# A change to a kernel

A Trainium2 kernel in Tile. Each change is traced through the code before it is run; then its result is given, and at the end why.

## The inputs

The reference program's inputs, by name, type and shape:

~~~text
x: float32 [16, 112, 256]
ctx_1024: float32 [16, 375, 256]
L0_xattn_Wq: float32 [256, 256]
L0_xattn_bq: float32 [256]
L0_xattn_Wk: float32 [256, 256]
L0_xattn_bk: float32 [256]
L0_xattn_Wv: float32 [256, 256]
L0_xattn_bv: float32 [256]
L0_ffn_w_router: float32 [256, 8]
L0_ffn_w_gating: float32 [256, 8]
L0_ffn_w_gate: float32 [8, 256, 1024]
L0_ffn_w_up: float32 [8, 256, 1024]
L0_ffn_w_down: float32 [8, 1024, 256]
~~~

## The kernel

This version passes the check below. Parts that the changes do not touch are left out, as marked.

~~~python
from contextlib import ExitStack
import concourse.bass as bass
import concourse.tile as tile
from concourse import mybir
from concourse.masks import make_identity
from concourse._compat import with_exitstack
F32 = mybir.dt.float32
FR = mybir.dt.float32r
AF = mybir.ActivationFunctionType
ALU = mybir.AluOpType
ET = mybir.EngineType
AX = mybir.AxisListType
PSUM = bass.MemoryType.PSUM
X_A11, X_A12, X_A22, X_S1, X_S2, X_S3, X_S4 = range(7)
# ... lines 15 to 24 left out
class Line:
# ... lines 26 to 30 left out
        self.uses = {}
# ... lines 32 to 34 left out
    def op(self, eng, cost, pri, emit, reads=(), writes=(), new=(), waits=(), kb=0, port=False):
        n = len(self.ops)
        if not isinstance(eng, tuple):
            eng, cost, go = (eng,), (cost,), emit
            emit = lambda e: go()
        deps = set()
        for k in reads:
            deps.update(self.writers[k])
        for k in waits:
            deps.update(self.uses[k])
        writes = tuple(writes) + tuple(x[1] for x in new)
        for k in tuple(reads) + writes:
            self.uses.setdefault(k, []).append(n)
        for k in writes:
            self.writers.setdefault(k, []).append(n)
        self.ops.append((eng, cost, pri, emit, deps, tuple(new), kb, port or eng == ("POOL",)))
        return n
    def run(self):
        ops = self.ops
        end, on, free = {}, {}, {}
        left = set(range(len(ops)))
        line = []
# ... lines 57 to 75 left out
        while left:
            ready = {}
            for n in left:
                engs, costs, pri, emit, deps, new, kb, port = ops[n]
# ... lines 80 to 107 left out
            kb, new, port = ops[n][6], ops[n][5], ops[n][7]
# ... lines 109 to 120 left out
        for at, n in sorted(line):
            ops[n][3](on[n])
        self.on = on
# ... lines 124 to 142 left out
):
    nc = tc.nc
    P = 128
    B, TQ, D = x.shape
    TK = cx.shape[1]
    E, _, FF = w_gate.shape
    KC = D // P
    NJ = FF // (2 * P)
    NT = B * TQ
    KT = 125
    NK = TK // KT
    G = 4
    GT = G * TQ
    NH = 2
    HT = NT // NH
    HB = B // NH
    N = HT // 2
    NTT = HT // P
    SCALE = 1.0 / 16.0
    EPS = 1e-5
    out_f = out.rearrange("b t d -> (b t) d")
    cpool = ctx.enter_context(tc.tile_pool(name="const", bufs=1))
    fpool = ctx.enter_context(tc.tile_pool(name="ffn", bufs=2))
    spool = ctx.enter_context(tc.tile_pool(name="small", bufs=3))
    pspool = ctx.enter_context(tc.tile_pool(name="ps", bufs=1, space=PSUM))
    ctx.enter_context(tc.manual_schedule(engines={ET.PE, ET.DVE, ET.Activation, ET.Pool}))
    V, GP = nc.vector, nc.gpsimd
    PASSES = ((0, 0), (0, 1), (1, 0))
    def f(t):
        return t.bitcast(F32)
    def psum(tag, name):
        return pspool.tile([P, 512], F32, tag=tag, name=name)
# ... lines 175 to 182 left out
    def buf(tag, shape, name, dtype=F32):
        if tag in AHEAD:
            fpool.tile([P, AHEAD.pop(tag)], F32, tag=f"ahead_{tag}", name=f"ahead_{tag}", bufs=1)
        return fpool.tile(shape, dtype, tag=tag, name=name, bufs=BUFS[tag])
# ... lines 187 to 193 left out
    warm = cpool.tile([P, G], F32, name="warm")
    ones = cpool.tile([1, P], F32, name="ones")
    nc.vector.memset(ones, 1.0)
    xs_hi = [[cpool.tile([P, N], FR, name=f"xs_hi{h}{i}") for i in range(7)] for h in range(NH)]
    xs_lo = [[cpool.tile([P, N], FR, name=f"xs_lo{h}{i}") for i in range(7)] for h in range(NH)]
    pairs = [(h, b, min(2, NTT - 2 * b)) for h in range(NH) for b in range((NTT + 1) // 2)]
    accs = {(h, b): cpool.tile([P, n, D], F32, name=f"acc{h}{b}") for h, b, n in pairs}
    acc = [accs[h, b][:, i, :] for h, b, n in pairs for i in range(n)]
    cw = cpool.tile([P, NT // P, E], F32, name="cw")
    r_sb = cpool.tile([P, KC], F32, name="r_sb")
# ... lines 204 to 219 stand in the diff
    wT = buf("d", [P, 2, KC, D], "wT")
    wv_b = buf("d", [P, 2, KC, D], "wv_b", FR)
    wv_hi, wv_lo = wv_b[:, 0], wv_b[:, 1]
    mix = buf("d", [P, 4, D], "mix")
# ... lines 224 to 236 stand in the diff
        }[i]
        nc.vector.tensor_tensor(o, u, v, op=op)
# ... lines 239 to 245 stand in the diff
        nc.gpsimd.tensor_sub(xs_lo[h][i][:, c0:c1], block_x(h, i, c0, c1), f(xs_hi[h][i][:, c0:c1]))
    steps = [(e, h, j, m) for e in range(E) for h in range(NH) for j in range(NJ) for m in range(2)]
    PER = 2 * NJ
    NW = E * PER
    wts = {}
# ... lines 251 to 254 left out
    def load_raw(k):
        e, i = divmod(k, PER)
        j, m = divmod(i, 2)
        fs = slice(2 * j * P, (2 * j + 2) * P)
        raw = buf("raw", [P, 4, P], f"raw{k}")
# ... lines 260 to 264 left out
    def load_rawd(q):
        e, j = divmod(q, NJ)
        fs = slice(2 * j * P, (2 * j + 2) * P)
        rawds[q] = buf("rawd", [P, 2, D], f"rawd{q}")
        nc.sync.dma_start(rawds[q], w_down[e, fs, :].rearrange("(s p) d -> p s d", p=P))
    def load_t(k):
        b12, b11, b22, b21 = (raws[k][:, i, :] for i in range(4))
        tt = buf("tt", [P, 4, P], f"tt{k}")
        t1, t2, t3, t4 = (tt[:, i, :] for i in range(4))
        nc.gpsimd.tensor_sub(t1, b12, b11)
        nc.gpsimd.tensor_sub(t3, b22, b12)
        nc.gpsimd.tensor_sub(t2, b22, t1)
        nc.gpsimd.tensor_sub(t4, b21, t2)
        tts[k] = tt
    def wparts(k):
        return ((slice(0, 3), raws[k][:, 1:4]), (slice(3, 7), tts[k]))
    def load_hi(k, part):
        if k not in wts:
            t = buf("w", [P, 2, 7, P], f"w{k}", FR)
            wts[k] = (t[:, 0], t[:, 1])
        d, w = wparts(k)[part]
        nc.scalar.copy(wts[k][0][:, d], w)
    def load_lo(k, *parts):
        for part in parts or (0, 1):
            d, w = wparts(k)[part]
            nc.gpsimd.tensor_sub(wts[k][1][:, d], w, f(wts[k][0][:, d]))
    def load_d(q, *parts):
        for part in parts or (0, 1):
            if part == 0:
                t = buf("d", [P, 2, 2, D], f"wd{q}", FR)
                wds[q] = (t[:, 0], t[:, 1])
                nc.scalar.copy(t[:, 0], rawds[q])
            else:
                nc.gpsimd.tensor_sub(wds[q][1], rawds[q], f(wds[q][0]))
# ... lines 299 to 305 stand in the diff
            if i < EARLY:
                continue
            n = i - 2
            if i > EARLY:
                plan(n - 2, "raw", k)
        else:
            n = 2 * PER * (e - 1) + PER + (2, 4, 6, 7, 8, 10, 12, 13)[i]
            plan(n - 2, "raw", k)
        if k > EARLY:
            plan(n - 1, "t", k)
        plan(n, "hi", k)
        plan(n + 1, "lo", k)
    for q in range(E * NJ):
# ... lines 319 to 325 stand in the diff
        for k in todo.pop((n, what), ()):
            {"raw": load_raw, "rawd": load_rawd, "t": load_t, "lo": load_lo, "d": load_d,
             "hi": load_hi}[what](k, *more)
    downs = []
    banks = {}
    done = {}
    def down_group():
        n, h, q, fi, t, hs, first, last = downs.pop(0)
        e = q // NJ
# ... lines 335 to 338 left out
        if opening:
            gather(t // 2)
            bk_[t // 2] = psum(f"D{t // 2}", f"pd{h}_{e}_{t // 2}")
        pd = bk_[t // 2][:, (t % 2) * D : (t % 2 + 1) * D]
# ... lines 343 to 350 left out
    def gather(bank, some=False):
# ... lines 352 to 366 left out
    def prod(n, ps, i, start, stop):
        e, h, j, m = steps[n]
        w_ = wts[e * PER + 2 * j + m]
        xi, wi = PROD[i]
        for s, (w, a) in enumerate(PASSES):
            nc.tensor.matmul(
                ps, w_[w][:, wi, :], (xs_hi, xs_lo)[a][h][xi],
                start=(start and s == 0), stop=(stop and s == 2), skip_group_check=True,
            )
    KEEP = 7
    def unwritten(d):
        n, _, _, fi, t = d[:5]
        halves = ((0,), (0, 1), (1,))[(t > 2) + (t > 3)]
        return n == newest[0] and any(f"hlo{T}{1 - fi}" in carry for T in halves)
    newest = [None]
    owed = [0]
    def fill(k, old_only=False):
        owed[0] += k
        while owed[0] and len(downs) > KEEP and not unwritten(downs[0]) and not (
            old_only and downs[0][0] == newest[0]
        ):
            down_group()
            owed[0] -= 1
        if len(downs) <= KEEP:
            owed[0] = 0
    sg = {}
    def tmp(tag, n):
        return buf(tag, [P, N], f"{tag}_{n}")
    def silu(n, blk, src, own=True):
        s = src if own else tmp("s", f"{n}s{blk[0]}")
        nc.scalar.activation(s, src, AF.Silu)
        sg[blk] = s
    carry = {}
    def finish(*names):
        for name in names:
            if name in carry:
                carry.pop(name)()
    def parts(hid, blk):
        T, F = blk
        return [t[:, T * N : (T + 1) * N] for t in hid[F]]
    def keep_hidden(hid, blk):
        hi, lo = parts(hid, blk)
        s = sg[blk]
        nc.scalar.copy(hi, s)
        carry["hlo%d%d" % blk] = lambda: nc.vector.tensor_sub(lo, s, f(hi))
    waiting = []
    def offer(n=1):
        while n and waiting:
            try:
                next(waiting[0])
                n -= 1
            except StopIteration:
                waiting.pop(0)
    def begin(n):
        for what in ("lo", "raw", "rawd", "t"):
            due(n, what)
        hi_now = todo.pop((n, "hi"), ())
        def hi(part):
            for k in hi_now:
                load_hi(k, part)
        hid = None
        if n % 2:
            hid = [
                (buf("hhi", [P, HT], f"hhi{n}_{F}", FR), buf("hlo", [P, HT], f"hlo{n}_{F}", FR)) for F in range(2)
            ]
        return hi, hid
    def leave(hid, blk):
        hi, lo = parts(hid, blk)
        s = sg[blk]
        carry["hhi%d%d" % blk] = lambda: nc.scalar.copy(hi, s)
# ... lines 437 to 479 stand in the diff
        hi, hid = begin(n)
        pa, pb, pc = (psum(t, f"p{t}{n}")[:, :N] for t in "ABC")
        if up:
            gather(2)
            gather(3)
        offer()
        prod(n, pa, 1, True, False)
        nc.scalar.copy(pb, pa)
        offer()
        prod(n, pc, 5, True, False)
        p5 = tmp("v1", f"{n}p5")
        nc.scalar.copy(p5, pc)
        finish("fourth")
# ... lines 493 to 509 stand in the diff
            hide((0, 0), pa)
            hi(1)
# ... lines 512 to 521 stand in the diff
        offer()
        prod(n, pe, 7, False, False)
        if up:
            keep_hidden(hid, (0, 0))
        else:
            silu(n, (0, 1), c12)
        c22 = tmp("s", f"{n}c22")
        nc.vector.tensor_add(c22, p5, pe)
        offer()
        if up:
            hide((0, 1), c12)
# ... lines 533 to 544 left out
        def fourth():
            prod(n, pe, 4, False, True)
            if up:
                hide((1, 0), pe)
                leave(hid, (1, 0))
            else:
                silu(n, (1, 0), pe, False)
        carry["fourth"] = fourth
    def queue_downs(n, hid):
        e, h, j, m = steps[n]
        order = [(0, t) for t in range(3)] + [(1, t) for t in range(NTT)] + [(0, t) for t in range(3, NTT)]
        if n == len(steps) - 1:
            order = [(F, t) for t in (0, 2, 4, 1, 3, 5, 6) for F in range(2)]
        seen = set()
        for F, t in order:
            last = j == NJ - 1 and t in seen
            seen.add(t)
# ... lines 562 to 568 stand in the diff
    banks_of = {}
    def copy_on(e, out, src):
        if e == "ACT":
            nc.scalar.copy(out, src)
        else:
            nc.vector.tensor_copy(out, src)
    EITHER = ("ACT", "DVE")
    def bank(key, shape):
        if key not in banks_of:
            name = "_".join(str(x) for x in key)
            banks_of[key] = psum(line.home[key], f"ps_{name}")
        return shaped(banks_of[key], shape)
    def own(bufs, key):
        return bufs[line.home[key] % len(bufs)]
    def many(name, *shape):
        return cpool.tile([P, *shape], F32, name=name)
    stx, mvx = many("stx", B, nc.vector.BN_STATS_DIM), many("mvx", B, nc.vector.BN_AGGR_DIM)
    st1, mv1 = many("st1", B, nc.vector.BN_STATS_DIM), many("mv1", B, nc.vector.BN_AGGR_DIM)
    rsx, nmx, rs1, nm1, cs = (many(n, B) for n in ("rsx", "nmx", "rs1", "nm1", "cs"))
    low, total = (many(n, B) for n in ("low", "total"))
    def load(pri, kb, emit, key, new=(), queue="SP"):
        op(queue, 0.45, pri, emit, writes=(key,), new=new, kb=kb)
    def row(queue, t, v):
        queue.dma_start(t[:1], v.rearrange("(o d) -> o d", o=1))
    def weight(queue, t, w):
        queue.dma_start(t, w.rearrange("(c p) d -> p c d", p=P))
# ... lines 595 to 613 stand in the diff
    def ctx_loaded(b):
        op("SP", 0.85, b - 3.5, lambda: load_ctx(b), new=(("ctx", ("ctx", b)),), kb=375)
    WARM = 7
    def idle():
        t = psum("A", "idle")
        for _ in range(WARM):
            nc.tensor.matmul(t, zero[:, :P], zero, start=True, stop=True)
    op("PE", 0.43 * WARM + 1.2, -50, idle)
    x_loaded(0)
    load(-19, 256, lambda: weight(nc.scalar, wn[:, 0], Wq), "wn0", queue="ACT")
    load(-18, 256, lambda: weight(nc.sync, wn[:, 1], Wk), "wn1")
    load(-17, 1, lambda: row(nc.scalar, b_b[:, 0], bq), "bq0", queue="ACT")
    load(-17, 1, lambda: row(nc.scalar, b_b[:, 1], bk), "bk0", queue="ACT")
    load(-17, 1, lambda: row(nc.scalar, bv_b, bv), "bv0", queue="ACT")
    op("ACT", 1.5, -16, lambda: nc.scalar.activation(warm, nhalf, AF.Exp), writes=("exp",))
    ctx_loaded(0)
    ctx_loaded(1)
    load(-1.9, 256, lambda: weight(nc.sync, wv, Wv), "wv")
# ... lines 632 to 638 stand in the diff
        op("PE", 0.45, pri, lambda: nc.tensor.matmul(bank(k, [P, D]), ones, t[:1], start=True, stop=True),
           reads=(name + "0",), new=(("bank", k),))
        op("ACT", 0.38, pri, lambda: nc.scalar.copy(t, bank(k, [P, D])), reads=(k,), writes=(name,))
    spread("bk", b_b[:, 1], -15)
    spread("bq", b_b[:, 0], -14)
    spread("bv", bv_b, -13)
    def turn_bias():
        for j in range(KC):
            nc.tensor.transpose(bank(("bkb",), [P, D])[:, j * P : (j + 1) * P], b_b[:, 1, j * P : (j + 1) * P], ident)
    op("PE", 0.22, -12, turn_bias, reads=("bk",), new=(("bank", ("bkb",)),))
    op("ACT", 0.38, -5, lambda: nc.scalar.copy(bkb.rearrange("p k q -> p (k q)"), bank(("bkb",), [P, D])),
       reads=(("bkb",),), writes=("bkb",))
# ... lines 651 to 694 left out
    op("PE", 0.87, -5, key_bias, reads=("bkb", ("wT", 0, 0), ("wT", 0, 1)), new=(("bank", ("vb",)),))
    op("DVE", 0.42, -5,
       lambda: nc.vector.tensor_scalar_mul(v_b, bank(("vb",), [P, D]), SCALE), reads=(("vb",),), writes=("v",))
    op("ACT", 0.63, 0, lambda: nc.scalar.copy(wv_hi, wv), reads=("wv",), writes=("wvh",))
    op("POOL", 1.27, 0, lambda: nc.gpsimd.tensor_sub(wv_lo, wv, f(wv_hi)), reads=("wv", "wvh"), writes=("wvb",))
    xn_t = {}
# ... lines 701 to 710 stand in the diff
            k = (g, part[0])
            for i in part:
                op("DVE", 0.62, pri, lambda i=i: stats(i), reads=("x0" if g + part[0] == 0 else ("xg", g),),
                   writes=(("st", *k),))
            op("DVE", 0.18, pri,
               lambda of=of: nc.vector.tensor_scalar_add(rsx[:TQ, of], mvx[:TQ, of, 1], EPS),
               reads=(("st", *k),), writes=(("va", *k),))
            op("POOL", 0.55 + 0.165 * (len(part) - 1), pri,
               lambda of=of, n=len(part): nc.gpsimd.tensor_tensor(
                   rsx[:TQ, of], rsx[:TQ, of], nhalf[:TQ, :n], op=ALU.pow),
               reads=(("va", *k),), writes=(("rs", *k),))
            op("DVE", 0.22, pri,
               lambda of=of: nc.vector.scalar_tensor_tensor(
                   nmx[:TQ, of], mvx[:TQ, of, 0], -1.0, rsx[:TQ, of], op0=ALU.mult, op1=ALU.mult),
               reads=(("rs", *k),), writes=[("nm", g, i) for i in part], port=True)
        def norm(i):
            if i % 2 == 0:
                xn_t[g, i // 2] = buf("tt", [TQ, 2, D], f"xn{g}_{i}")
# ... lines 729 to 740 stand in the diff
            key = ("xn", g, i // 2)
            by_dve = g == 0 and i % 2
            reads = [("nm", g, i), "x0" if g == 0 and i < 2 else ("xg", g)]
            if i % 2:
                reads.append(("xno", g, i // 2))
            elif i:
                reads.append(("xno", g, 0))
            elif g:
                reads.append(("xnd", g - 1))
            op("DVE" if by_dve else "ACT", 0.43 if by_dve else 0.55, pri, lambda i=i: norm(i), reads=reads,
               writes=((key,) if i % 2 else (("xno", g, i // 2),)) + (("xnd", g),),
# ... lines 752 to 758 stand in the diff
                nc.tensor.transpose(
                    bank(("xT", g, k), [P, GT])[:, i * TQ : (i + 1) * TQ],
                    xn_t[g, i // 2][:, i % 2, k * P : (k + 1) * P], ident[:TQ, :TQ],
                )
        for k in range(KC):
            op("PE", 0.4, pri, lambda k=k: turn(k), reads=(("xn", g, 0), ("xn", g, 1)),
               new=(("bank", ("xT", g, k)),))
            op(EITHER, (0.54, 0.6), pri, lambda e, k=k: copy_on(e, xnT_b[k], bank(("xT", g, k), [P, GT])),
               reads=(("xT", g, k),), new=((f"xnT{k}", ("xnT", g, k)),))
        def project(m):
            for k in range(KC):
                nc.tensor.matmul(
                    bank(("qk", g, m, 0), [P, GT]), m_sb[:, k, m * P : (m + 1) * P], xnT_b[k],
                    start=(k == 0), stop=(k == KC - 1),
                )
        for m in range(KC):
            op("PE", 1.51, pri, lambda m=m: project(m), reads=("m", ("xnT", g, 0), ("xnT", g, 1)),
               new=(("bank", ("qk", g, m, 0)),))
            op("ACT", 0.63, pri,
# ... lines 778 to 784 stand in the diff
                out=junk[:TQ], in0=xn_t[g, i // 2][:, i % 2, :], in1=v_b[:TQ], scale=1.0, scalar=0.0,
                op0=ALU.mult, op1=ALU.add, accum_out=cs[:TQ, b : b + 1],
            )
        for i in range(G):
            op("DVE", 0.52, pri + 0.5, lambda i=i: bias(i), reads=(("xn", g, i // 2), "v"), writes=(("c0", g),),
               port=True)
        op("DVE", 0.22, pri + 0.5,
           lambda: nc.vector.tensor_scalar(cs[:TQ, at], cs[:TQ, at], bqk_b[:TQ], None, op0=ALU.add),
           reads=(("c0", g), "bqk"), writes=(("c", g),))
    def batch(b):
        g, i = divmod(b, G)
        some = (BANKS[4:],) if b >= B - 2 else ()
        col = slice(b, b + 1)
        ct = lambda: own(ctx_b, ("ctx", b))
        ctT = lambda k: own(s_b[:6], ("ctT", b, k))[:, :TK]
        p = lambda: own(s_b[6:8], ("p", b))[:TQ, :TK]
        pT = lambda: own(s_b[8:], ("pT", b))[:KT, : NK * TQ].rearrange("p (c t) -> p c t", c=NK)
        aT = lambda: own(aT_b, ("aT", b))
        x1 = lambda: own(x1_b, ("x1", b))
# ... lines 804 to 851 left out
        op(EITHER, (0.36, 0.4), b, lambda e: copy_on(e, aT()[:, 0], bank(("aa", b), [P, KC, TQ])),
           reads=(("aa", b),), new=(("aT", ("aT", b)),))
        op("DVE", 0.41, b,
           lambda: nc.vector.tensor_sub(aT()[:, 1], bank(("aa", b), [P, KC, TQ]), f(aT()[:, 0])),
           reads=(("aa", b), ("aT", b)), writes=(("aTl", b),))
        def project():
            for k in range(KC):
                for s, (a, w) in enumerate(PASSES):
                    nc.tensor.matmul(
                        bank(("po", b), [TQ, D]), aT()[:, a, k, :], (wv_hi, wv_lo)[w][:, k, :],
                        start=(k == 0 and s == 0), stop=(k == KC - 1 and s == 2),
                    )
# ... lines 864 to 870 stand in the diff
            t0 = b * TQ
            while t0 < (b + 1) * TQ:
                tt, p0 = divmod(t0, P)
                n = min(P - p0, (b + 1) * TQ - t0)
                nc.sync.dma_start(acc[tt][p0 : p0 + n, :], x1()[t0 - b * TQ : t0 - b * TQ + n, :])
                t0 += n
        op("SP", 0.9, b - 10, keep, reads=(("x1", b),), kb=112)
        def stats():
            nc.vector.bn_stats(st1[:TQ, b, :], x1())
# ... lines 880 to 892 left out
        op("ACT", 0.2, b - 0.5,
           lambda: nc.scalar.activation(nm1[:TQ, col], nm1[:TQ, col], AF.Copy, scale=rs1[:TQ, col]),
           reads=(("rs1", b),), writes=(("nm1", b),))
        op("ACT", 0.55, b - 0.5, norm, reads=(("x1", b), ("nm1", b)), new=(("x1n", ("x1n", b)),))
# ... lines 897 to 900 left out
                )
        op("PE", 0.21, b, turn_x1, reads=(("x1n", b),), new=(("bank", ("xx", b), *some),))
        h, at = divmod(b, HB)
# ... lines 904 to 912 stand in the diff
    lmx = spool.tile([P, NTT, 2], F32, tag="lmx", name="lmx", bufs=1)
    lpr = spool.tile([P, NTT, E], F32, tag="lpr", name="lpr", bufs=1)
    lps = spool.tile([P, NTT], F32, tag="lps", name="lps", bufs=1)
    def route(h):
        key = ("lg", h)
        pri = (9.3, 21)[h]
        lg = lgs[h]
        def logits(j):
            for k in range(KC):
                nc.tensor.matmul(
                    bank(key, [P, NTT, 2 * E])[:, j, :], x1T[h][:, k, j * P : (j + 1) * P], wr[:, k, :],
                    start=(k == 0), stop=(k == KC - 1),
                )
        for j in range(NTT):
            b0, b1 = j * P // TQ, (j * P + P - 1) // TQ
            op("PE", 0.46, pri, lambda j=j: logits(j),
               reads=["wr"] + [("x1T", h * HB + b) for b in range(b0, b1 + 1)] + ([key] if j else []),
               writes=((key,) if j else ()), new=(() if j else (("bank", key, *((BANKS[4:],) if h else ())),)))
        op("ACT", 0.26, pri,
           lambda: nc.scalar.copy(lg, bank(key, [P, NTT, 2 * E]).rearrange("p j (s e) -> p j s e", s=2)),
           reads=(key,), writes=(("l", h),))
        def shift():
            nc.vector.reduce_max(lmx, lg, axis=AX.X)
            nc.vector.tensor_sub(lg, lg, lmx.unsqueeze(3).to_broadcast([P, NTT, 2, E]))
        op("DVE", 0.9, pri, shift, reads=[("l", h)] + ([("cw", 0)] if h else []), writes=(("ls", h),))
# ... lines 938 to 944 stand in the diff
        def shares():
            nc.vector.tensor_mul(lg, lg, lmx.unsqueeze(3).to_broadcast([P, NTT, 2, E]))
            nc.vector.tensor_mul(lpr, lg[:, :, 0, :], lg[:, :, 1, :])
        def rest():
# ... lines 949 to 951 left out
        def weights():
            nc.vector.tensor_mul(
# ... lines 954 to 960 stand in the diff
        op("DVE", 0.6, pri + 12, rest, reads=(("w2", h),), writes=(("w3", h),))
        op("DVE", 0.3, pri + 12, weights, reads=(("w3", h),), writes=(("cw", h),))
    def split(h, i, pri, *reads):
        op("ACT", 0.57, pri, lambda: split_hi(h, i), reads=reads, writes=(("xh", h, i),))
        op("POOL", 1.12, pri, lambda: split_lo(h, i), reads=(("xh", h, i),) + reads, writes=(("xs", h, i),))
    early = lambda h: [("x1T", h * HB + b) for b in range(HB // 2)]
    late = lambda h: [("x1T", h * HB + b) for b in range(HB // 2, HB)]
    route(0)
    for h in range(NH):
        for i in (X_A11, X_A12):
            split(h, i, (6.5, 28)[h], *early(h))
    for n, i in enumerate((X_S1, X_S2, X_S3, X_S4)):
        op("DVE", 0.63, 9.5 + 0.1 * n, lambda i=i: sum_x(0, i),
           reads=early(0) + late(0) + [("sx", k) for k in (X_S1, X_S2, X_S3, X_S4)[:n]], writes=(("sx", i),),
           port=True)
# ... lines 976 to 994 stand in the diff
        pri = 11 + k
        op("SP", 0.45, pri - 3, lambda k=k: load_raw(k), new=(("raw", ("raw", k)),), kb=256)
        op("POOL", 1.9, pri, lambda k=k: load_t(k), reads=(("raw", k), ("xnd", B // G - 1)), new=(("tt", ("t", k)),))
        for part in range(2):
            op("ACT", (0.52, 0.63)[part], pri, lambda k=k, part=part: load_hi(k, part),
               reads=(("raw", k), ("t", k)) + ((("wh", k - 1 + part),) if k + part else ()), writes=(("wh", k),),
               waits=PLACES[k])
        for part in range(2):
            op("POOL", (1.02, 1.31)[part], pri, lambda k=k, part=part: load_lo(k, part),
               reads=(("wh", k), ("raw", k), ("t", k)), writes=(("w", k),))
    op("SP", 0.45, 11, lambda: load_raw(EARLY), new=(("raw", ("raw", EARLY)),), kb=256)
    op("POOL", 1.9, 29.5, lambda: load_t(EARLY), reads=(("raw", EARLY),), new=(("tt", ("t", EARLY)),))
    op("SP", 0.45, 9, lambda: load_rawd(0), writes=("rawd",), waits=("bq", "bk"), kb=256)
    op("ACT", 0.63, 13.5, lambda: load_d(0, 0), reads=("rawd",), writes=("d0h",), waits=("wn0", "wn1"))
    op("POOL", 1.3, 13.5, lambda: load_d(0, 1), reads=("rawd", "d0h"), writes=("d0",))
    e0 = {}
    def first(tag, i, start, stop):
# ... lines 1012 to 1014 left out
    def P1(tag, i, start, stop, reads=(), fresh=False):
        key = ("first", tag)
# ... lines 1017 to 1024 left out
    def add(out, u, v, *reads, waits=()):
        def go():
            if out not in e0:
                e0[out] = tmp("s", f"0{out}")
            nc.vector.tensor_add(e0[out], e0[u], e0[v])
        op("DVE", 0.63, 30, go, reads=reads, writes=((out, len(reads), v),), waits=waits)
        return (out, len(reads), v)
    P1("A", 1, True, False, fresh=True)
    op("ACT", 0.54, 30, v1_, reads=(("first", "A"),), writes=("v1",),
       waits=[("aT", B - 2), ("aTl", B - 2)])
    P1("B", 6, True, True, fresh=True)
# ... lines 1036 to 1044 stand in the diff
    P1("B", 4, True, True, reads=(w16,))
# ... lines 1046 to 1074 stand in the diff
            piece()
            yield
# ... lines 1077 to 1083 stand in the diff
    for _ in range(3):
        down_group()
    finish("fourth", "hhi11", "hhi10", "hlo00", "hlo01", "hlo11", "hlo10")
    while downs:
# ... lines 1088 to 1090 left out
    assert not todo, todo
# ... lines 1092 to 1097 left out
def kernel(**inputs):
# ... lines 1099 to 1105 left out
    for name in _INS:
        a = _np.ascontiguousarray(inputs[name])
        arrays[f"in_{name}_dram"] = a
        args.append(
            nc.dram_tensor(
# ... lines 1111 to 1113 left out
    for i, (shape, dtype) in enumerate(_OUTS):
        dt = _mybir.dt.from_np(_np.dtype(dtype))
        args.append(nc.dram_tensor(f"out_{i}_dram", shape, dt, kind="ExternalOutput").ap())
# ... lines 1117 to 1121 left out
~~~

## The check

Each version is built for the chip and then run in the instruction-level simulator with its race detector on. The run must end, and the outputs must be finite and agree with the reference within bounds. A version can fail by a data race, a semaphore race, a deadlock, NaN or inf, wrong values, a read of memory that it has not written, or a refusal by the build. The simulator fills memory that was never written with NaN and refuses most reads of bytes that still belong to an earlier tile. Tile gives a tile its slot at its first write; tiles of one tag take their slots in the order in which the code first writes them, while other ready work may be reordered; a deadlock over slots is found when the kernel is built. The race detector takes semaphore waits and drains, with what follows from them, as order. Queue order serves between TensorE's matmuls and transposes, except in the row-tile case below; on another engine it does not order a compute instruction's write after an earlier compute instruction's read, whatever the distance. It also counts as data races, when nothing orders them, two engines on one PSUM bank and 32-partition quadrant, reads included; two matmuls from different row tiles of one tiling mode into one bank and quadrant; and two Pool instructions in which different Q7 cores both read or both write the same 16 partitions, the cores being counted from each operand's start partition. A wait on an engine's compute instruction covers its earlier compute instructions. Most reads of SBUF or PSUM bytes last written under another tensor's name are refused, padding included.

## Change 1, to the kernel above

~~~diff
--- before.py
+++ after.py
@@ -204,16 +204,21 @@
     bqk_b = cpool.tile([P, 1], F32, name="bqk_b")
     wr = cpool.tile([P, KC, 2 * E], F32, name="wr")
     WF = 2 * 7 * P
-    wide = [buf("w", [P, WF], f"wide{i}") for i in range(7)]
+    wide = [buf("w", [P, WF], f"wide{i}") for i in range(8)]
     mixed = [wide[i] for i in (3, 0, 1)]
-    xg_b = [t[:TQ, : G * D].rearrange("t (b d) -> t b d", b=G) for t in mixed]
-    qk_b = [[wide[4][:, (2 * m + i) * GT : (2 * m + i + 1) * GT] for i in range(2)] for m in range(KC)]
-    xnT_b = [wide[5][:, k * GT : (k + 1) * GT] for k in range(KC)]
-    x1_b = [wide[5][:TQ, KC * GT + i * D : KC * GT + (i + 1) * D] for i in range(3)]
-    x1T = [wide[i].rearrange("p (k t) -> p k t", k=KC) for i in (2, 6)]
-    sx = buf("w", [P, 4, N], "sx")
-    ctx_b = [buf(("hhi", "hlo")[i % 2], [KT, NK, D], f"ctx{i}") for i in range(8)]
+    ctx_t = [buf(("hhi", "hlo")[i % 2], [P, HT], f"ctx{i}") for i in range(8)]
+    ctx_b = [t[:KT, : NK * D].rearrange("p (c d) -> p c d", c=NK) for t in ctx_t]
     ctx_b += [t[:KT, G * D : G * D + NK * D].rearrange("p (c d) -> p c d", c=NK) for t in mixed]
+    xg_b = [[t[:TQ, : G * D].rearrange("t (b d) -> t b d", b=G)] for t in mixed]
+    xg_b.append([t[:TQ, : 2 * D].rearrange("t (b d) -> t b d", b=2) for t in ctx_t[5:7]])
+    qk_b = [
+        [wide[4][:, (2 * m + i) * GT : (2 * m + i + 1) * GT] for i in range(2)]
+        + [ctx_t[7][:, m * GT : (m + 1) * GT]]
+        for m in range(KC)
+    ]
+    xnT_b = [wide[6][:, k * GT : (k + 1) * GT] for k in range(KC)]
+    x1_b = [wide[6][:TQ, KC * GT + i * D : KC * GT + (i + 1) * D] for i in range(3)]
+    x1T = [wide[i].rearrange("p (k t) -> p k t", k=KC) for i in (2, 7)]
     s_b = [buf("s", [P, N], f"s{i}") for i in range(11)]
     aT_b = [buf("v1", [P, 2, KC, TQ], f"aT{i}", FR) for i in range(2)]
     wn = buf("d", [P, 2, KC, D], "wn")
@@ -224,13 +229,16 @@
     m_sb, bv_b, v_b = mix[:, :KC], mix[:, KC], mix[:, KC + 1]
     b_b = buf("rawd", [P, 2, D], "b_b")
     wv = buf("rawd", [P, KC, D], "wv")
+    sx = [[wide[5][:, k * N : (k + 1) * N] for k in range(4)]]
+    sx.append([f(t).rearrange(r)[:, k * N : (k + 1) * N] for t, r in (
+        (wv_b, "p s k d -> p (s k d)"), (mix, "p k d -> p (k d)")) for k in range(2)])
     junk = acc[-1]
     bkb = buf("y", [P, D], "bkb").rearrange("p (k q) -> p k q", k=KC)
     def blocks_of_x(h, c0, c1):
         return [x1T[h][:, k, s * N + c0 : s * N + c1] for s in range(2) for k in range(KC)]
     def sum_x(h, i, c0=0, c1=N):
         a11, a12, a21, a22 = blocks_of_x(h, c0, c1)
-        s1, s2, s3, s4 = (sx[:, k, c0:c1] for k in range(4))
+        s1, s2, s3, s4 = (sx[h][k][:, c0:c1] for k in range(4))
         o, u, v, op = {
             X_S1: (s1, a21, a22, ALU.add), X_S2: (s2, s1, a11, ALU.subtract),
             X_S3: (s3, a11, a21, ALU.subtract), X_S4: (s4, a12, s2, ALU.subtract),
@@ -239,7 +247,7 @@
     def block_x(h, i, c0, c1):
         a11, a12, a21, a22 = blocks_of_x(h, c0, c1)
         blocks = {X_A11: a11, X_A12: a12, X_A22: a22}
-        return blocks[i] if i in blocks else sx[:, i - X_S1, c0:c1]
+        return blocks[i] if i in blocks else sx[h][i - X_S1][:, c0:c1]
     def split_hi(h, i, c0=0, c1=N):
         nc.scalar.copy(xs_hi[h][i][:, c0:c1], block_x(h, i, c0, c1))
     def split_lo(h, i, c0=0, c1=N):
@@ -299,7 +307,7 @@
     todo = {}
     def plan(n, what, k):
         todo.setdefault((n, what), []).append(k)
-    EARLY = 3
+    EARLY = 6
     for k in range(NW):
         e, i = divmod(k, PER)
         if e == 0:
@@ -319,7 +327,7 @@
         e, j = divmod(q, NJ)
         if q == 0:
             continue
-        n = 2 * j + 1 if e == 0 else 2 * PER * (e - 1) + PER + 2 * j + 7
+        n = 2 * j + 2 if e == 0 else 2 * PER * (e - 1) + PER + 2 * j + 7
         plan(n - 3, "rawd", q)
         plan(n, "d", q)
     def due(n, what, *more):
@@ -437,43 +445,98 @@
         carry["hlo%d%d" % blk] = lambda: nc.vector.tensor_sub(lo, s, f(hi))
     def hide(blk, src):
         nc.vector.tensor_mul(sg[blk], sg[blk], src)
-    def second_step():
-        n = 1
+    early_ = {}
+    def early_step(n, script):
         hi, hid = begin(n)
-        pb, pc, pe = (psum(t, f"p{t}{n}")[:, :N] for t in "BCE")
-        pa = e0["pa1"]
-        offer()
-        finish("silu01")
-        prod(n, pb, 6, True, True)
-        w16 = tmp("s", f"{n}w")
-        nc.vector.tensor_add(w16, e0["v11"], pb)
-        newest[0] = n
-        offer()
-        hi(0)
-        prod(n, pc, 5, True, False)
-        prod(n, pa, 2, False, True)
-        hi(1)
-        due(n, "d")
-        prod(n, pe, 7, True, True)
-        u3 = tmp("s", f"{n}u")
-        nc.vector.tensor_add(u3, w16, pe)
-        c22 = tmp("s", f"{n}c22")
-        nc.vector.tensor_add(c22, u3, pc)
-        prod(n, pb, 4, True, True)
-        nc.vector.tensor_add(u3, u3, pb)
-        hide((0, 0), pa)
-        offer(2)
-        keep_hidden(hid, (0, 0))
-        prod(n, pc, 3, False, True)
-        nc.vector.tensor_add(w16, w16, pc)
-        hide((1, 1), c22)
-        leave(hid, (1, 1))
-        offer(2)
-        hide((1, 0), u3)
-        leave(hid, (1, 0))
-        hide((0, 1), w16)
-        leave(hid, (0, 1))
-        queue_downs(n, hid)
+        st = early_[n] = {"hid": hid}
+        if n == 1:
+            st.update(pa=e0["pa1"], pb=e0["pb1"])
+        def ps(name):
+            if name not in st:
+                tag = "D3" if name == "pa" and n == 2 else name[1].upper()
+                st[name] = psum(tag, f"p{name[1].upper()}{n}")[:, :N]
+            return st[name]
+        def new(name, tag):
+            st[name] = tmp(tag, f"{n}{name}")
+            return st[name]
+        def gated(k, blk):
+            if k == 0:
+                return e0[{(0, 0): "A", (0, 1): "c12", (1, 0): "c21", (1, 1): "c22"}[blk]]
+            return early_[k][{(0, 0): "pa", (0, 1): "c12", (1, 0): "pe", (1, 1): "c22"}[blk]]
+        for word in script.split():
+            what, _, of = word.partition(":")
+            if of:
+                k, blk = int(of[0]), tuple(int(x) for x in of[1:])
+            if what == "P1":
+                prod(n, ps("pa"), 1, True, False)
+            elif what == "P2":
+                prod(n, ps("pa"), 2, False, True)
+            elif what == "P3":
+                prod(n, ps("pc"), 3, False, True)
+                nc.vector.tensor_add(new("c12", "s"), st["w16"], ps("pc"))
+            elif what == "P4":
+                prod(k, early_[k]["pe"], 4, False, True)
+            elif what == "P5":
+                prod(n, ps("pc"), 5, True, False)
+            elif what == "P6":
+                prod(n, ps("pb"), 6, False, True)
+            elif what == "P7":
+                prod(n, ps("pe"), 7, False, False)
+                nc.vector.tensor_add(new("c22", "s"), st["p5"], ps("pe"))
+            elif what == "toB":
+                nc.scalar.copy(ps("pb"), ps("pa"))
+            elif what == "p5":
+                nc.scalar.copy(new("p5", "v1"), ps("pc"))
+            elif what == "toE":
+                nc.scalar.copy(ps("pe"), ps("pb"))
+            elif what == "w16":
+                nc.vector.tensor_copy(new("w16", "v1"), ps("pb"))
+            elif what == "silu":
+                silu(k, blk, gated(k, blk), blk in ((0, 1), (1, 1)) or k == 0 and blk == (1, 0))
+                early_[k, blk] = sg[blk]
+            elif what == "hide":
+                nc.vector.tensor_mul(early_[k - 1, blk], early_[k - 1, blk], gated(k, blk))
+            elif what == "hhi":
+                nc.scalar.copy(parts(early_[k]["hid"], blk)[0], early_[k - 1, blk])
+            elif what in ("hlo", "glo"):
+                hi_, lo_ = parts(early_[k]["hid"], blk)
+                (V if what == "hlo" else GP).tensor_sub(lo_, early_[k - 1, blk], f(hi_))
+            elif what == "exps":
+                tail[0]()
+            elif what in ("hi0", "hi1"):
+                hi(int(what[2]))
+            elif what == "d":
+                due(n, "d")
+            elif what == "offer":
+                offer()
+            elif what == "downs":
+                newest[0] = n
+                fill(7)
+            else:
+                assert what == "queue", what
+                newest[0] = n
+                queue_downs(n, hid)
+    def left_over(n, names):
+        for name in names:
+            what, blk = name[:3], (int(name[3]), int(name[4]))
+            hi, lo = parts(early_[n]["hid"], blk)
+            s = early_[n - 1, blk]
+            if what == "hhi":
+                carry[name] = lambda hi=hi, s=s: nc.scalar.copy(hi, s)
+            else:
+                carry[name] = lambda hi=hi, lo=lo, s=s: nc.vector.tensor_sub(lo, s, f(hi))
+        def fourth():
+            prod(n, early_[n]["pe"], 4, False, True)
+            s = early_[n - 1, (1, 0)]
+            nc.vector.tensor_mul(s, s, early_[n]["pe"])
+        carry["fourth"] = fourth
+    LEFT = ("hhi11", "hhi10", "hlo00", "hlo01", "hlo11", "hlo10", "hhi00", "hhi01")
+    SCRIPTS = {
+        1: """P2 P6 toE w16 P5 p5 exps silu:000 P7 P3 silu:011 hide:100 hide:111 queue""",
+        2: """P1 toB P5 p5 P4:1 P6 toE w16 hhi:100 silu:001 silu:010 P2 P3 hide:101 P7 hide:110 hlo:100 offer""",
+        3: """P1 toB P5 p5 silu:200 P4:2 silu:211 P6 toE w16 hhi:101 silu:201 P2 hide:300 hlo:101
+              hhi:111 P3 hlo:111 P7 silu:210 hide:301 hide:311 d offer downs hhi:110 offer queue hlo:110""",
+    }
     def step(n):
         e, h, j, m = steps[n]
         up = m == 1
@@ -493,17 +556,15 @@
         if up:
             newest[0] = n
         else:
-            if n > 2:
-                finish("hhi11", "hlo00", "hlo01")
+            finish("hhi00", "hhi01", "hhi11", "hlo00", "hlo01")
             gather(0)
         prod(n, pb, 6, False, True)
         pe = psum("E", f"pE{n}")[:, :N]
         nc.scalar.copy(pe, pb)
         w16 = tmp("v1", f"{n}w")
         nc.vector.tensor_copy(w16, pb)
-        if n > 2:
-            finish("hhi10")
-            hi(0)
+        finish("hhi10")
+        hi(0)
         offer()
         prod(n, pa, 2, False, True)
         if up:
@@ -512,10 +573,8 @@
             due(n, "d")
         else:
             silu(n, (0, 0), pa, False)
-            if n == 2:
-                hi(0)
-                finish("hhi01", "hhi11", "hhi10")
             hi(1)
+            due(n, "d")
         prod(n, pc, 3, False, True)
         c12 = tmp("s", f"{n}c12")
         nc.vector.tensor_add(c12, w16, pc)
@@ -562,7 +621,7 @@
             downs.append((n, h, e * NJ + j, 1 - F, t, hid[F], j == 0, last))
     BANKS = ("A", "B", "C", "E", "D0", "D1", "D2", "D3")
     line = Line({
-        "bank": BANKS, "xg": 3, "ctx": 11, "xnT0": 1, "xnT1": 1, "qk0": 2, "qk1": 2, "ctT": 6, "p": 2,
+        "bank": BANKS, "xg": 4, "ctx": 11, "xnT0": 1, "xnT1": 1, "qk0": (0, 1, 2), "qk1": (0, 1, 2), "ctT": 6, "p": 2,
         "pT": 3, "aT": 2, "x1": 3, "x1n": 2, "tt": 2, "raw": 3,
     })
     op = line.op
@@ -595,19 +654,28 @@
     def load_router():
         nc.sync.dma_start(wr[:, :, :E], w_router.rearrange("(c p) e -> p c e", p=P))
         nc.sync.dma_start(wr[:, :, E:], w_gating.rearrange("(c p) e -> p c e", p=P))
+    def x_at(g, i):
+        parts = own(xg_b, ("xg", g))
+        n = G // len(parts)
+        return parts[i // n][:, i % n, :]
     def load_x(g):
-        nc.sync.dma_start(own(xg_b, ("xg", g)), x[g * G : (g + 1) * G].rearrange("b t d -> t b d"))
+        b = g * G
+        for t in own(xg_b, ("xg", g)):
+            n = t.shape[1]
+            nc.sync.dma_start(t, x[b : b + n].rearrange("b t d -> t b d"))
+            b += n
     def load_ctx(b):
         t = own(ctx_b, ("ctx", b))
         src = cx[b].rearrange("(p c) d -> p c d", c=NK)
         nc.sync.dma_start(t[:TQ], src[:TQ])
         nc.sync.dma_start(t[TQ:], src[TQ:])
     def load_x0(i):
-        t = own(xg_b, ("xg", 0))
+        t = own(xg_b, ("xg", 0))[0]
         nc.sync.dma_start(t[:, i : i + 2, :], x[i : i + 2].rearrange("b t d -> t b d"))
     def x_loaded(g):
         if g:
-            op("SP", 0.45, 4 * g - 6, lambda: load_x(g), new=(("xg", ("xg", g)),), kb=448)
+            op("SP", 0.45 if g < 3 else 0.9, 4 * g - 6, lambda: load_x(g), new=(("xg", ("xg", g)),),
+               waits=(("ctx", 5), ("ctx", 6)) if g == 3 else (), kb=448)
             return
         op("SP", 0.45, -22, lambda: load_x0(0), writes=("x0",), new=(("xg", ("xg", 0)),), kb=224)
         op("SP", 0.45, -22, lambda: load_x0(2), writes=(("xg", 0),), kb=224)
@@ -632,7 +700,7 @@
     load(1.0, 16, load_router, "wr")
     for b in range(2, B):
         ctx_loaded(b)
-    for g in range(1, B // G):
+    for g in range(1, B // G - 1):
         x_loaded(g)
     def spread(name, t, pri):
         k = ("b", name)
@@ -701,10 +769,10 @@
     def group(g):
         pri = 4 * g - 2.5 if g else -6
         at = slice(g * G, (g + 1) * G)
-        xt = lambda: own(xg_b, ("xg", g))
+        xt = lambda i: x_at(g, i)
         def stats(i):
             b = g * G + i
-            nc.vector.bn_stats(stx[:TQ, b, :], xt()[:, i, :])
+            nc.vector.bn_stats(stx[:TQ, b, :], xt(i))
             nc.vector.bn_aggr(mvx[:TQ, b, :], stx[:TQ, b, :])
         for part in ((0, 1), (2, 3)) if g == 0 else (range(G),):
             of = slice(g * G + part[0], g * G + part[-1] + 1)
@@ -729,12 +797,12 @@
             b = g * G + i
             if g == 0 and i % 2:
                 nc.vector.tensor_scalar(
-                    xn_t[g, i // 2][:, i % 2, :], xt()[:, i, :], mvx[:TQ, b, 0:1], rsx[:TQ, b : b + 1],
+                    xn_t[g, i // 2][:, i % 2, :], xt(i), mvx[:TQ, b, 0:1], rsx[:TQ, b : b + 1],
                     op0=ALU.subtract, op1=ALU.mult,
                 )
             else:
                 nc.scalar.activation(
-                    xn_t[g, i // 2][:, i % 2, :], xt()[:, i, :], AF.Identity,
+                    xn_t[g, i // 2][:, i % 2, :], xt(i), AF.Identity,
                     bias=nmx[:TQ, b : b + 1], scale=rsx[:TQ, b : b + 1],
                 )
         for i in range(G):
@@ -752,7 +820,7 @@
                new=(() if i % 2 else (("tt", key),)), port=by_dve)
         for i in range(G):
             op("POOL", 0.83, pri + 2,
-               lambda i=i: nc.gpsimd.tensor_add(xt()[:, i, :], xt()[:, i, :], bv_b[:TQ]),
+               lambda i=i: nc.gpsimd.tensor_add(xt(i), xt(i), bv_b[:TQ]),
                reads=(("xn", g, 0), ("xn", g, 1), ("xg", g), "bv"), writes=(("xb", g, i),))
         def turn(k):
             for i in range(G):
@@ -778,7 +846,8 @@
                lambda m=m: nc.scalar.activation(
                    own(qk_b[m], ("qk", g, m)), bank(("qk", g, m, 0), [P, GT]), AF.Identity,
                    bias=r_sb[:, m : m + 1]),
-               reads=(("qk", g, m, 0), "r"), new=((f"qk{m}", ("qk", g, m)),))
+               reads=(("qk", g, m, 0), "r"), new=((f"qk{m}", ("qk", g, m), (0, 1, 0, 2)[g]),),
+               waits=(("ctx", 7),) if g == 3 else ())
         def bias(i):
             b = g * G + i
             nc.vector.tensor_tensor_reduce(
@@ -864,7 +933,7 @@
         op("PE", 0.75, b, project, reads=(("aT", b), ("aTl", b), "wvb"), new=(("bank", ("po", b), *some),))
         op("DVE", 0.5, b,
            lambda: nc.vector.scalar_tensor_tensor(
-               x1(), bank(("po", b), [TQ, D]), total[:TQ, col], own(xg_b, ("xg", g))[:, i, :],
+               x1(), bank(("po", b), [TQ, D]), total[:TQ, col], x_at(g, i),
                op0=ALU.mult, op1=ALU.add),
            reads=(("po", b), ("rl", b), ("xb", g, i), ("xg", g)), new=(("x1", ("x1", b)),))
         def keep():
@@ -904,9 +973,12 @@
         op(EITHER, (0.36, 0.4), b,
            lambda e: copy_on(e, x1T[h][:, :, at * TQ : (at + 1) * TQ], bank(("xx", b), [P, KC, TQ])),
            reads=(("xx", b),), writes=(("x1T", b),))
-    for g in range(B // G):
+    for g in range(B // G - 1):
         group(g)
     for b in range(B):
+        if b == B - G:
+            x_loaded(B // G - 1)
+            group(B // G - 1)
         batch(b)
     tail = []
     lgs = [spool.tile([P, NTT, 2, E], F32, tag=f"lg{h}", name=f"lg{h}", bufs=1) for h in range(NH)]
@@ -938,7 +1010,8 @@
         def exps():
             nc.scalar.activation(lg[:, :, 0, :], lg[:, :, 0, :], AF.Exp)
             nc.scalar.activation(lg[:, :, 1, :], lg[:, :, 1, :], AF.Exp, scale=10.0)
-        op("ACT", 0.5, pri, exps, reads=(("ls", h),), writes=(("le", h), "exp"))
+        if not h:
+            op("ACT", 0.5, pri, exps, reads=(("ls", h),), writes=(("le", h), "exp"))
         def sums():
             nc.vector.reduce_sum(lmx, lg, axis=AX.X)
             nc.vector.reciprocal(lmx, lmx)
@@ -954,7 +1027,7 @@
                 cw[:, h * NTT : (h + 1) * NTT, :], lpr, lps.unsqueeze(2).to_broadcast([P, NTT, E])
             )
         if h:
-            tail.extend((sums, shares, rest, weights))
+            tail.extend((exps, sums, shares, rest, weights))
             return
         op("DVE", 0.5, pri + 12, sums, reads=(("le", h),), writes=(("w1", h),))
         op("DVE", 0.55, pri + 12, shares, reads=(("w1", h),), writes=(("w2", h),))
@@ -976,19 +1049,10 @@
     for i in (X_S2, X_S1, X_S3, X_A22, X_S4):
         split(0, i, 10.5, *late(0), *([("sx", i)] if i != X_A22 else []))
     route(1)
-    M = N // 2
-    there = [("x1T", HB + b) for b in (0, 1, HB // 2, HB // 2 + 1)]
-    SUMS = (X_S1, X_S2, X_S3, X_S4)
-    for n, i in enumerate(SUMS):
-        op("DVE", 0.36, 29 + 0.1 * n, lambda i=i: sum_x(1, i, 0, M),
-           reads=there + [("sx1", k) for k in SUMS[:n]] + [("xs", 0, k) for k in SUMS], writes=(("sx1", i),),
-           port=True)
-    for i in (X_A22, X_S1, X_S2, X_S3, X_S4):
-        of = there + ([("sx1", i)] if i != X_A22 else [])
-        op("ACT", 0.37, 29, lambda i=i: split_hi(1, i, 0, M), reads=of, writes=(("xh1", i),))
-        op("POOL", 0.62, 29, lambda i=i: split_lo(1, i, 0, M), reads=[("xh1", i)] + of, writes=(("xs1", i),))
     PLACES = {
         0: [("xg", 1), ("ctx", 9)], 1: [("xg", 2), ("ctx", 10)], 2: [("x1T", b) for b in range(HB)],
+        3: [("xg", 0), ("ctx", 8)], 4: [("qk", g, m) for g in range(3) for m in range(KC)],
+        5: [("sx", i) for i in (X_S1, X_S2, X_S3, X_S4)],
     }
     raw_of = {}
     for k in range(EARLY):
@@ -1036,9 +1100,6 @@
     w16 = add("w", "v1", "B", "v1", ("first", "B"), waits=tail_s)
     P1("C", 5, True, False, fresh=True)
     P1("A", 2, False, True, reads=("v1",))
-    def silu0():
-        silu(0, (0, 0), e0["A"], False)
-    op("ACT", 1.9, 30, silu0, reads=(("first", "A"), "exp", w16), writes=("silu0",))
     P1("E", 7, True, True, fresh=True)
     u3 = add("u", "w", "E", w16, ("first", "E"))
     c22 = add("c22", "u", "C", u3, ("first", "C"))
@@ -1046,29 +1107,28 @@
     c21 = add("c21", "u", "B", u3, ("first", "B"), c22)
     P1("C", 3, False, True, reads=(c22,))
     c12 = add("c12", "w", "C", u3, c21, ("first", "C"), c22)
-    op("ACT", 0.58, 30, lambda: silu(0, (1, 1), e0["c22"]), reads=(c22, c21, "silu0"), writes=("silu11",))
-    op("ACT", 0.58, 30, lambda: silu(0, (1, 0), e0["c21"]), reads=(c21, "silu11"), writes=("silu10",))
     def second():
         e0["pa1"] = bank(("second",), [P, N])
         prod(1, e0["pa1"], 1, True, False)
-    def v1_second():
-        e0["v11"] = tmp("v1", 1)
-        nc.scalar.copy(e0["v11"], e0["pa1"])
-    op("PE", 0.61, 31, second, reads=(("w", 1), ("xs", 0, X_A11)), new=(("bank", ("second",), BANKS[4:]),))
-    line.uses["second",].append(None)
-    op("ACT", 0.54, 31, v1_second, reads=(("second",), "v1"), writes=("v11",), waits=[("aT", B - 1), ("aTl", B - 1)])
+    def seed():
+        e0["pb1"] = bank(("pb1",), [P, N])
+        nc.scalar.copy(e0["pb1"], e0["pa1"])
+    op("PE", 0.61, 31, second, reads=(("w", 1), ("xs", 0, X_A11)), new=(("bank", ("second",), "D2"),))
+    op("ACT", 0.54, 31, seed, reads=(("second",),), new=(("bank", ("pb1",), "B"),))
+    for key in (("second",), ("pb1",), ("first", "A")):
+        line.uses[key].append(None)
     line.run()
-    carry["silu01"] = lambda: silu(0, (0, 1), e0["c12"])
     for what in ("raw", "rawd"):
         due(0, what)
     def later(what, *blocks):
-        return lambda: [what(1, i, M, N) for i in blocks]
+        return lambda: [what(1, i) for i in blocks]
     REST = {
-        3: [later(sum_x, X_S1, X_S2), later(split_hi, X_A22), later(split_lo, X_A22), later(sum_x, X_S3),
-            later(split_hi, X_S1, X_S2), later(sum_x, X_S4)],
-        4: [later(split_lo, X_S1), later(split_hi, X_S3), later(split_lo, X_S2), later(split_hi, X_S4),
-            later(split_lo, X_S3), later(split_lo, X_S4)],
-        7: tail[:1], 8: tail[1:2], 9: tail[2:3], 10: tail[3:],
+        3: [later(sum_x, X_S1), later(sum_x, X_S2)],
+        4: [later(split_hi, X_A22), later(sum_x, X_S3), later(split_lo, X_A22), later(sum_x, X_S4),
+            later(split_hi, X_S1), later(split_lo, X_S1)],
+        5: [later(split_hi, X_S2), later(split_lo, X_S2), later(split_hi, X_S3), later(split_lo, X_S3),
+            later(split_hi, X_S4), later(split_lo, X_S4)],
+        7: tail[1:2], 8: tail[2:3], 9: tail[3:4], 10: tail[4:],
     }
     def parts_of(pieces):
         for piece in pieces:
@@ -1077,7 +1137,12 @@
     for n in range(1, len(steps)):
         if n in REST:
             waiting.append(parts_of(REST[n]))
-        step(n) if n > 1 else second_step()
+        if n in SCRIPTS:
+            early_step(n, SCRIPTS[n])
+        else:
+            step(n)
+        if n == 3:
+            left_over(3, LEFT)
         offer()
         assert not waiting
     KEEP = 0
~~~

### Trace

1. Hunks in order.
- `wide` goes from 7 to 8 and the separate `sx` tile goes. `ctx_t` becomes [P, HT]. `xg_b` gains a fourth place in `ctx_t[5:7]`, and `qk_b` a third in `ctx_t[7]`. `xnT_b`/`x1_b` move to `wide[6]`, and `x1T` to `wide[2]` and `wide[7]`.
- `sx[0]` lies in `wide[5]`; `sx[1]` lies in `wv_b` and `mix`. `sum_x` and `block_x` index by h.
- `EARLY` goes from 3 to 6. Down weights of expert 0 are planned one step later.
- `second_step` is replaced by `early_step`, `SCRIPTS` for steps 1 to 3, and `left_over`; PSUM tags A, B, C, E, D2, D3.
- `step` loses its n == 2 branches and gains `due(n, "d")`.
- Line slots: `xg` 4, `qk` with explicit places. `x_at` is added, and group 3 is issued before batch 12, with waits on ctx 5, 6 and 7.
- The `exps` of half 1 move to `tail[0]`. The half-split sums of half 1 go. `PLACES` gains 3 to 5.
- `silu0` and the other early silus go. `seed` puts `pb1` in bank B, and `second` takes D2. `REST` is rearranged.

2. Sizes. The load of one x group is 448 KiB, which gives TQ = 112 with D = 256, so GT = 448, HT = 896, N = 448, WF = 1792. `x1_b` ends at 896 + 768 = 1664, inside 1792. `ctx_b` needs 3·256 = 768 of 896. The third `qk` place needs 2·448 = 896, exactly HT. `sx[0]` needs 4·448 = 1792, exactly WF, and each half of `sx[1]` needs 896 of 1024. Tag `w` still has eight early tiles, as seven plus `sx` made before. Everything fits.

3. Does `sx[1]` overwrite live data? `wv_b` is read by the batch `project` operations, and `mix` holds `m_sb`, `bv_b`, `v_b`; all these readers lie in `line.run()`, before `REST` starts at step 3. Both are views of the same tiles, so the tracked accesses order them. The next owners are the `d` tiles, in order: q = 0 takes the first, q = 1 comes at step 4, q = 2 at step 6, q = 3 at step 8. The last read of `sx[1]` is `split_lo` of X_S4 in step 5, and `assert not waiting` confirms it has been emitted by then. This closes.

4. Is `x1T[1]` in `wide[7]` gone before w7 is written? w7 has n = 5: its hi parts are written in step 5. The last readers of `wide[7]` are `split_lo` of X_A22 and `sum_x` of X_S4, both in `REST[4]`. Closed.

5. Group 3 in the ctx tiles: `x_loaded(3)` and `group(3)` are registered when b == 12, so batches 5, 6 and 7 have already put their uses in `line.uses`. Its waits therefore cover those readers. Which slot Line gives ctx 11 to 15 and xg 3 is decided in lines left out (57 to 120); nothing printed contradicts slots 0 to 4 and 3.

6. Seeds in PSUM. `seed` copies `pa1` to bank B on ScalarE, then P6 accumulates with start False. By the Trainium skill's PSUM page, engine writes leave the written bits alone, so they must be set already: `P1("B", 4, True, True)` wrote N columns there. Bank E likewise had `P1("E", 7, True, True)`. These seeds accumulate as wanted.

7. Script 1 by hand. P2 ends `pa1` in D2; P6 adds to `pb1`; `toE` makes `pE1`; w16, P5, p5 and exps follow, and `silu:000` reads bank A; P7 adds to `pE1` and c22 follows; P3; `silu:011`; `hide:100` and `hide:111`. Each operand exists by the time of its word. `pE1` is still open: step 1's product 4 is left for script 2.

8. Script 2 by hand, bank E. The words are `P1 toB P5 p5 P4:1 P6 toE w16 hhi:100 silu:001 silu:010 P2 P3 hide:101 P7 hide:110`. `P4:1` ends `pE1` with `prod(k, early_[k]["pe"], 4, False, True)`. Then `toE` calls `ps("pe")`; the tag is `name[1].upper()`, "E", as only `pa` at n == 2 differs. So `pE2` is a new tile of tag E in `pspool`, which has `bufs=1`. Its first write is this ScalarE copy.

9. Question: has every reader of `pE1` come before that copy? `hide:110` gives k = 1, blk = (1, 0), and runs `tensor_mul(early_[0, (1, 0)], early_[0, (1, 0)], gated(1, (1, 0)))`. `gated` for k = 1 returns `early_[1]["pe"]`, which is `pE1`. That reader comes seven words after `w16` and after `toE`. So the slot of tag E is freed only when `hide:110` is done, while `pE2` needs the slot at `toE`.

10. Can the scheduler pull `hide:110` ahead? `tc.manual_schedule` names PE, DVE, Activation and Pool, so these engines keep the code's order. `hide:110` needs `early_[0, (1, 0)]`, written by `silu:010` on ScalarE after `toE` on the same engine. On VectorE it stands behind the c22 addition of P7, which reads `pE2`. Even with some freedom the data chain remains: step 2's c22 needs `toE`. With the code's order, `toE` waits for the release of `pE1`, the release waits for `hide:110`, and `hide:110` waits for `silu:010`, queued behind `toE`. This is a cycle.

11. Does another bank save it? `early_[1]["pe"]` is stored once, by `toE` in script 1, with tag E; no later word rebinds it or copies it to SBUF. `early_[0, (1, 0)]` is the SBUF factor, not the product. Nothing breaks the cycle.

12. Script 3 repeats the pattern: `toE` makes `pE3`, yet `silu:210` reads `gated(2, (1, 0))`, which is `pE2`, on ScalarE after that `toE`. By contrast, the steps from 4 on call `finish("fourth")` before their own `pE` tile, so the last reader of the previous tile precedes it.

13. Remaining places: the tail indices (exps at 0, then 1 to 4), `plan` for k = 6 and 7 (hi at 4 and 5, lo at 5 and 6), and the offer counts of `REST[3]` (two pieces, three offers) hold. Nothing here fails earlier.

14. Weighing. The slot cycle on tag E in script 2 is fixed by code order and met on any schedule that keeps it. No race or value question can be reached first, since the slots are settled while the kernel is built. The forecast is that the build finds a deadlock, with `pE2` waiting for `pE1`.

Verdict before the run: it deadlocks (chance of passing: 5 in 100).

### Result

The version deadlocked.

~~~text
DeadlockException: Deadlock detected!
Tile rawd3_1757 (needed by I-1758, InstDMACopy from kernel.py::277) is waiting for a slot of tag 'rawd' of pool 'ffn' (bufs=2); all of that tag's slots are held by rawd1_1504, rawd2_1586.
Tile raw9_2125 (needed by I-2126, InstDMACopy from kernel.py::268) is waiting for a slot of tag 'raw' of pool 'ffn' (bufs=3); all of that tag's slots are held by raw6_1294, raw7_1584, raw8_1976.
Tile pE2_1561 (needed by I-1562, InstTensorCopy from kernel.py::491) is waiting for a slot of tag 'E' of pool 'ps' (bufs=1); all of that tag's slots are held by pE1_1516.
If the tiles on a line above must be live at the same time, raise bufs= for their tag or give some of them another tag.
  line 1182, in kernel: with _tile.TileContext(nc) as tc:
~~~

## Trying a fix

Steps 8 to 10 found it: the message's `pE2_1561` wants the one slot of `E`, held by `pE1_1516`; step 12 names script 3's twin. Step 2's `pe` needs its own bank. D2 cures both, with written bits left by `pa1` for the seed; the `tag` line decides.

~~~diff
--- before.py
+++ after.py
@@ -454,5 +454,6 @@
         def ps(name):
             if name not in st:
-                tag = "D3" if name == "pa" and n == 2 else name[1].upper()
+                own_bank = {"pa": "D3", "pe": "D2"} if n == 2 else {}
+                tag = own_bank.get(name, name[1].upper())
                 st[name] = psum(tag, f"p{name[1].upper()}{n}")[:, :N]
             return st[name]
~~~

`pE2` takes D2, whose tenant `pa1` is last read by `hide:100` in script 1. `pE3` then waits in E only for `hide:110`, a word of script 2. The first seven down groups open D0 and D1, so D2 is wanted again after `silu:210`. The `rawd` and `raw` lines should follow from the stall. The remaining risk is a second fault in left-out lines, such as the counts passed to `fill`; it looks small. Chance of passing: 86 in 100.

The patched version was refused by the build.

~~~text
DOES NOT COMPILE: [INTERNAL_ERROR] [NCC_INLA001] Unhandled exception with message: === BIR verification failed ===
Reason: Instruction output is consumed by FP32r matmult I-476 but is not rounded to FP32r
Instruction: I-1640
Opcode: TensorTensor
Instruction Source: (TensorTensor: I-1640)Source Kernel "kernel:"File "kernel.py",line 246
Output index: 0
Argument AP:
Access Pattern: [[1024,128],[1,448]]
Offset: 0
Memory Location: {wv_b_156}@SB<0,201216>(128x4096)#Internal DebugInfo: <wv_b_156||[128, 2, 2, 256]>
[cut]
~~~

### A second try, on top of the first

The deadlock is gone; the build now reaches a fault it hid. The message, cut at its end, says TensorTensor I-1640 at line 246 writes 448 elements at offset 0 of `wv_b_156` unrounded, though FP32r matmul I-476 consumes that tile. The tile is `FR`, and `project` multiplies by `wv_hi` and `wv_lo`. `sx.append` puts S1 and S2 of half 1 there through `f`, so `sum_x` writes F32. Trace step 3 checked lifetimes, not this rule. The sums must stay unrounded, since `split_lo` needs their remainder, so they need an F32 tile. `wT` is F32, equally large, and its likely last readers end in `line.run()`. `mix` is F32 already; `sx[0]` lies in the F32 `wide[5]`.

~~~diff
--- before.py
+++ after.py
@@ -232,5 +232,5 @@
     sx = [[wide[5][:, k * N : (k + 1) * N] for k in range(4)]]
     sx.append([f(t).rearrange(r)[:, k * N : (k + 1) * N] for t, r in (
-        (wv_b, "p s k d -> p (s k d)"), (mix, "p k d -> p (k d)")) for k in range(2)])
+        (wT, "p s k d -> p (s k d)"), (mix, "p k d -> p (k d)")) for k in range(2)])
     junk = acc[-1]
     bkb = buf("y", [P, D], "bkb").rearrange("p (k q) -> p k q", k=KC)
~~~

No F32 sum then lands in a tile that an FP32r matmul reads. `wT` holds 1024 elements, and 896 are used. Its slot now stays held through step 5, but `wv_b` is free after the batches, so down weight 1 can take that slot at step 4; weights 2 and 3 come at steps 6 and 8, after the last sums are read. The risk is a left-out use of `wT`, or values not yet tested. Chance of passing: 83 in 100.

The patched version passed the check.

The pass confirms D2 for `pE2` and `wT` for the two sums. It does not prove one by one the eighteen words of script 2, which all stayed as they were, and the patched version was not run on a chip. The first try placed the remaining risk in left-out lines; the second fault stood in a printed one, the `sx.append` line. The patch cures both faults and gives up no part of the change. D2 is held longer, until `silu:210`, and `wT` through step 5. Where weight 1 lands rests on left-out `BUFS`, and where the first use of `wT` ends rests on lines left out.

## Why change 1 failed

Tile frees a slot only after its tile's last access, and `tc.manual_schedule` keeps the code's order on PE, DVE and Activation. So no access to a one-slot tile may wait, through data or through an engine's kept order, for the next tile's first write. Before the change, `step` had `finish("fourth")` ahead of its `pE` tile, and `second_step` read `pe` at once into `u3`. The `rawd` and `raw` waits were followers: they went with the cycle.

The second rule is the build's: an arithmetic result written into a tile that an FP32r matmul consumes, such as this TensorTensor's, has to be rounded to FP32r. The verifier held a later sum to it, although that sum is written after `line.run()`, where `project` is emitted. Before the change `sx` was an F32 tile of its own.

On a chip. The build stops while the instructions are being ordered, so no program exists and nothing reaches a chip.

The trace in hindsight. Steps 8 to 10 decided the first result.

Step 9, "seven words after `w16`": `hide:110` is the eighth word after `w16` and the ninth after `toE`.

Step 10, "the data chain remains": `hide:110` reads only `early_[0, (1, 0)]` and `pE1`, and neither comes from `pE2`. Only the kept engine order closes the cycle.

Step 12's second cycle, `silu:210` behind script 3's `toE`, is real by the code but was not met alone. In the patched version `pE2` lies in D2, so both words keep their places.

Step 3, "This closes": it followed lifetimes and missed that `wv_b` is an `FR` tile, which the build refused once the deadlock was gone.

Steps 2 to 4 leaned on left-out `BUFS` values, and step 5 on Line's left-out slot choice; the pass shows only that they serve together.

To carry over. When a manually ordered script carries a tile into the next step and its tag has no free slot, find the accesses still to come and check that neither they nor what feeds them must wait, through data or an engine's kept order, for the first write of the next tile of that tag. When a buffer is reused, check its dtype as well as its lifetime.
